# Self-attention Q/K projection moved one tile ahead during the lead-in steps, across the tensor, scalar and vector streams

A Trainium2 kernel in raw Bass, reviewed for correctness before it was run.

## The reference

~~~python
import numpy as np
import jax
import jax.numpy as jnp
def _softmax(x, axis=-1):
    return jax.nn.softmax(x, axis=axis)
def _gelu(x):
    return jax.nn.gelu(x, approximate=True)
def _silu(x):
    return jax.nn.silu(x)
def _sigmoid(x):
    return jax.nn.sigmoid(x)
def _layernorm(x, axis=-1, eps=1e-05):
    m = jnp.mean(x, axis=axis, keepdims=True)
    v = jnp.var(x, axis=axis, keepdims=True)
    return (x - m) / jnp.sqrt(v + eps)
def _scatter_add(tgt, idx, src, axis=0):
    return tgt.at[idx].add(src)
def _segment_sum(src, seg, n):
    return jax.ops.segment_sum(src, seg, n)
kernel_name = 'mk_decoder_postln_d1_seqx_r4_d3a475'
def setup_inputs(seed: int=0):
    np.random.seed(seed)
    _w = jnp.asarray
    def _rec_inputs():
        import jax
        import jax.numpy as jnp
        _rk = jax.random.key(seed)
        x = -0.0002928 + 1 * jax.random.normal(jax.random.fold_in(_rk, 1), (128, 128, 256), jnp.float32)
        _lenS = 128 - jax.random.randint(jax.random.fold_in(_rk, 7), (128,), 0, max(1, 128 // 4) + 1, jnp.int32)
        _lenS2 = 128 - jax.random.randint(jax.random.fold_in(_rk, 8), (128,), 0, max(1, 128 // 4) + 1, jnp.int32)
        _ctx_1024P = jax.random.normal(jax.random.fold_in(_rk, 11), (128, 16, 256), jnp.float32)
        _ctx_1024c = jax.random.dirichlet(jax.random.fold_in(_rk, 511), 0.3 * jnp.ones((16,), jnp.float32), (128, 128))
        _ctx_1024t = jnp.einsum('bsk,bkd->bsd', _ctx_1024c, _ctx_1024P)
        _ctx_1024t = _ctx_1024t * jax.lax.rsqrt(jnp.mean(jnp.square(_ctx_1024t)) + 1e-12) * 0.953939
        ctx_1024 = 4.13588e-05 + 0.999923 * (_ctx_1024t + 0.3 * jax.random.normal(jax.random.fold_in(_rk, 611), (128, 128, 256), jnp.float32))
        return (x, ctx_1024)
    x, ctx_1024 = _rec_inputs()
    def _L0_attn_setup():
        import jax, jax.numpy as jnp
        import numpy as np
        MODEL_DIM = 256
        HEADS = 16
        HEAD_DIM = MODEL_DIM // HEADS
        B, T = (2, 512)
        TB_LEN = 125
        key = jax.random.key(seed)
        ks = jax.random.split(key, 12)
        s = 0.02
        d = MODEL_DIM
        return {'x': jax.random.normal(ks[0], (B, T, d), dtype=jnp.float32), 'Wq': jax.random.normal(ks[1], (d, d), dtype=jnp.float32) * s, 'bq': jnp.zeros((d,), jnp.float32), 'Wk': jax.random.normal(ks[2], (d, d), dtype=jnp.float32) * s, 'bk': jnp.zeros((d,), jnp.float32), 'Wv': jax.random.normal(ks[3], (d, d), dtype=jnp.float32) * s, 'bv': jnp.zeros((d,), jnp.float32), 'Wo': jax.random.normal(ks[4], (d, d), dtype=jnp.float32) * s, 'bo': jnp.zeros((d,), jnp.float32), 'et_gate': jax.random.normal(ks[5], (1, 1, 1), dtype=jnp.float32), 'is_gate': jax.random.normal(ks[6], (1, 1, 1), dtype=jnp.float32), 'time_bias': jnp.linspace(-1.0, 1.0, TB_LEN, dtype=jnp.float32).reshape(1, 1, TB_LEN)}
    _L0_attn_all = _L0_attn_setup()
    _L0_attn_in = {k: v for k, v in _L0_attn_all.items() if k in ('Wq', 'bq', 'Wk', 'bk', 'Wv', 'bv', 'Wo', 'bo', 'et_gate', 'is_gate', 'time_bias')}
    del _L0_attn_all
    def _L0_xattn_setup():
        import jax, jax.numpy as jnp
        import numpy as np
        HIDDEN = 256
        NUM_HEADS = 16
        HEAD_DIM = HIDDEN // NUM_HEADS
        key = jax.random.key(seed)
        k1, k2, k3, k4, k5, k6 = jax.random.split(key, 6)
        B, SQ, SKV = (4, 256, 512)
        s = HIDDEN ** (-0.5)
        return {'xq': jax.random.normal(k1, (B, SQ, HIDDEN), jnp.float32), 'xkv': jax.random.normal(k2, (B, SKV, HIDDEN), jnp.float32), 'Wq': jax.random.normal(k3, (HIDDEN, HIDDEN), jnp.float32) * s, 'Wkv': jax.random.normal(k4, (2 * HIDDEN, HIDDEN), jnp.float32) * s, 'Wout': jax.random.normal(k5, (HIDDEN, HIDDEN), jnp.float32) * s, 'bout': jax.random.normal(k6, (HIDDEN,), jnp.float32) * 0.01}
    _L0_xattn_all = _L0_xattn_setup()
    _L0_xattn_in = {k: v for k, v in _L0_xattn_all.items() if k in ('Wq', 'Wkv', 'Wout', 'bout')}
    del _L0_xattn_all
    def _L0_ffn_setup():
        import jax, jax.numpy as jnp
        import numpy as np
        BLOCK = 16
        _GRID = jnp.array([0.0, 0.5, 1.0, 1.5, 2.0, 3.0, 4.0, 6.0], dtype=jnp.float32)
        _MID = jnp.array([0.25, 0.75, 1.25, 1.75, 2.5, 3.5, 5.0], dtype=jnp.float32)
        def fp4_quant_dequant(x):
            shape = x.shape
            xb = x.reshape(shape[:-1] + (shape[-1] // BLOCK, BLOCK))
            scale = jnp.max(jnp.abs(xb), axis=-1, keepdims=True) / 6.0
            scale = jnp.maximum(scale, jnp.float32(1e-12))
            xn = xb / scale
            idx = jnp.searchsorted(_MID, jnp.abs(xn))
            q = _GRID[idx] * jnp.sign(xn) * scale
            return q.reshape(shape)
        def fp4_linear(x, w):
            xq = fp4_quant_dequant(x)
            wq = fp4_quant_dequant(w)
            return jnp.einsum('bsk,nk->bsn', xq, wq)
        key = jax.random.key(seed)
        k1, k2, k3, k4 = jax.random.split(key, 4)
        H, I = (256, 704)
        x = jax.random.normal(k1, (4, 1024, H), dtype=jnp.float32)
        w_gate = jax.random.normal(k2, (I, H), dtype=jnp.float32) * 0.02
        w_up = jax.random.normal(k3, (I, H), dtype=jnp.float32) * 0.02
        w_down = jax.random.normal(k4, (H, I), dtype=jnp.float32) * 0.02
        return {'x': x, 'w_gate': w_gate, 'w_up': w_up, 'w_down': w_down}
    _L0_ffn_all = _L0_ffn_setup()
    _L0_ffn_in = {k: v for k, v in _L0_ffn_all.items() if k in ('w_gate', 'w_up', 'w_down')}
    del _L0_ffn_all
    return {'x': x, 'ctx_1024': ctx_1024, 'L0_attn_Wq': _L0_attn_in['Wq'], 'L0_attn_bq': _L0_attn_in['bq'], 'L0_attn_Wk': _L0_attn_in['Wk'], 'L0_attn_bk': _L0_attn_in['bk'], 'L0_attn_Wv': _L0_attn_in['Wv'], 'L0_attn_bv': _L0_attn_in['bv'], 'L0_attn_Wo': _L0_attn_in['Wo'], 'L0_attn_bo': _L0_attn_in['bo'], 'L0_attn_et_gate': _L0_attn_in['et_gate'], 'L0_attn_is_gate': _L0_attn_in['is_gate'], 'L0_attn_time_bias': _L0_attn_in['time_bias'], 'L0_xattn_Wq': _L0_xattn_in['Wq'], 'L0_xattn_Wkv': _L0_xattn_in['Wkv'], 'L0_xattn_Wout': _L0_xattn_in['Wout'], 'L0_xattn_bout': _L0_xattn_in['bout'], 'L0_ffn_w_gate': _L0_ffn_in['w_gate'], 'L0_ffn_w_up': _L0_ffn_in['w_up'], 'L0_ffn_w_down': _L0_ffn_in['w_down']}
def reference(x, ctx_1024, L0_attn_Wq, L0_attn_bq, L0_attn_Wk, L0_attn_bk, L0_attn_Wv, L0_attn_bv, L0_attn_Wo, L0_attn_bo, L0_attn_et_gate, L0_attn_is_gate, L0_attn_time_bias, L0_xattn_Wq, L0_xattn_Wkv, L0_xattn_Wout, L0_xattn_bout, L0_ffn_w_gate, L0_ffn_w_up, L0_ffn_w_down):
    import jax
    import jax.numpy as jnp
    def _L0_attn_ref(x, Wq, bq, Wk, bk, Wv, bv, Wo, bo, et_gate, is_gate, time_bias):
        import jax, jax.numpy as jnp
        import numpy as np
        MODEL_DIM = 256
        HEADS = 16
        HEAD_DIM = MODEL_DIM // HEADS
        B, T = (2, 512)
        TB_LEN = 125
        Bb, Tt, D = x.shape
        H, hd = (HEADS, HEAD_DIM)
        Q = (x @ Wq.T + bq).reshape(Bb, Tt, H, hd).transpose(0, 2, 1, 3)
        K = (x @ Wk.T + bk).reshape(Bb, Tt, H, hd).transpose(0, 2, 1, 3)
        V = (x @ Wv.T + bv).reshape(Bb, Tt, H, hd).transpose(0, 2, 1, 3)
        scores = jnp.einsum('bhqd,bhkd->bhqk', Q, K) / jnp.sqrt(jnp.float32(hd))
        pos = jnp.arange(Tt)[None, :] - jnp.arange(Tt)[:, None]
        idx = jnp.clip(pos + TB_LEN // 2, 0, TB_LEN - 1)
        tp = time_bias[:, :, idx]
        tp = jnp.squeeze(tp, axis=1)[None, None]
        scores = scores + jax.nn.sigmoid(et_gate) * tp + is_gate
        attn = jax.nn.softmax(scores, axis=-1)
        context = jnp.matmul(attn, V)
        context = context.transpose(0, 2, 1, 3, 4).reshape(Bb, Tt, D)
        return context @ Wo.T + bo
    def _L0_xattn_ref(xq, xkv, Wq, Wkv, Wout, bout):
        import jax, jax.numpy as jnp
        import numpy as np
        HIDDEN = 256
        NUM_HEADS = 16
        HEAD_DIM = HIDDEN // NUM_HEADS
        B, SQ, H = xq.shape
        SKV = xkv.shape[1]
        scale = HEAD_DIM ** (-0.5)
        q = (xq @ Wq.T).reshape(B, SQ, NUM_HEADS, HEAD_DIM)
        kv = (xkv @ Wkv.T).reshape(B, SKV, 2, NUM_HEADS, HEAD_DIM)
        k, v = (kv[:, :, 0], kv[:, :, 1])
        att = jax.nn.softmax(jnp.einsum('bxhd,byhd->bhxy', q, k) * scale, axis=-1)
        x = jnp.einsum('bhxy,byhd->bxhd', att, v).reshape(B, SQ, H)
        return x @ Wout.T + bout
    def _L0_ffn_ref(x, w_gate, w_up, w_down):
        import jax, jax.numpy as jnp
        import numpy as np
        BLOCK = 16
        _GRID = jnp.array([0.0, 0.5, 1.0, 1.5, 2.0, 3.0, 4.0, 6.0], dtype=jnp.float32)
        _MID = jnp.array([0.25, 0.75, 1.25, 1.75, 2.5, 3.5, 5.0], dtype=jnp.float32)
        def fp4_quant_dequant(x):
            shape = x.shape
            xb = x.reshape(shape[:-1] + (shape[-1] // BLOCK, BLOCK))
            scale = jnp.max(jnp.abs(xb), axis=-1, keepdims=True) / 6.0
            scale = jnp.maximum(scale, jnp.float32(1e-12))
            xn = xb / scale
            idx = jnp.searchsorted(_MID, jnp.abs(xn))
            q = _GRID[idx] * jnp.sign(xn) * scale
            return q.reshape(shape)
        def fp4_linear(x, w):
            xq = fp4_quant_dequant(x)
            wq = fp4_quant_dequant(w)
            return jnp.einsum('bsk,nk->bsn', xq, wq)
        gate = fp4_linear(x, w_gate)
        y = fp4_linear(x, w_up)
        h = jax.nn.silu(gate) * y
        return fp4_linear(h, w_down)
    x = _layernorm(x + _L0_attn_ref(x, L0_attn_Wq, L0_attn_bq, L0_attn_Wk, L0_attn_bk, L0_attn_Wv, L0_attn_bv, L0_attn_Wo, L0_attn_bo, L0_attn_et_gate, L0_attn_is_gate, L0_attn_time_bias), axis=-1)
    x = _layernorm(x + _L0_xattn_ref(x, ctx_1024, L0_xattn_Wq, L0_xattn_Wkv, L0_xattn_Wout, L0_xattn_bout), axis=-1)
    x = _layernorm(x + _L0_ffn_ref(x, L0_ffn_w_gate, L0_ffn_w_up, L0_ffn_w_down), axis=-1)
    return x
_drawn_inputs = setup_inputs
def setup_inputs(seed=0):
    import zlib
    import numpy as np
    out = dict(_drawn_inputs(seed))
    spreads = {'L0_attn_bq': (0.0, 0.8),
     'L0_attn_bk': (0.0, 0.8),
     'L0_attn_bv': (0.0, 0.289),
     'L0_attn_bo': (0.0, 0.1)}
    factors = {'L0_attn_Wq': 8.0,
     'L0_attn_Wk': 8.0,
     'L0_attn_Wv': 6.286,
     'L0_attn_time_bias': 8.0,
     'L0_xattn_bout': 5.937}
    for name, (base, spread) in spreads.items():
        noise = np.random.default_rng([zlib.crc32(name.encode()), seed]).standard_normal(out[name].shape)
        drawn = base * np.exp(spread * noise) if base else spread * noise
        out[name] = jnp.asarray(drawn.astype(out[name].dtype))
    for name, factor in factors.items():
        out[name] = (out[name] * factor).astype(out[name].dtype)
    return out
~~~

## The kernel before

This version passed the check below.

Parts that the change does not touch are left out, as marked.

~~~python
from contextlib import ExitStack
import concourse.bass as bass
from concourse import mybir
ALU = mybir.AluOpType
ACT = mybir.ActivationFunctionType
AX_X = mybir.AxisListType.X
F32 = mybir.dt.float32
F16 = mybir.dt.float16
BF16 = mybir.dt.bfloat16
U32 = mybir.dt.uint32
P = 128
D = 256
KC = D // P
H = 16
HD = D // H
ROWS = 32
GROUPS = P // ROWS
PER_BANK = H // GROUPS
I = 704
IP = 768
IC = IP // P
HALF = I // 2
BLK = 16
LEAD = 3
LAG = H + 1
SCALE = HD ** -0.5
EPS = 1e-5
TINY = 1e-12
NUDGE = 1.0 + 2.0 ** -22
EXPONENT = 0x7F800000
W_SCALE = 16.0
F_SCALE = 64.0
H_BITS = 6
PARTS = ((0, 0), (0, 1), (1, 0))
ROUND_HALF = 1.5 * 2.0 ** 22
SEMS = (
    "weights_in gates_in init_done sig_tanh wq_done wt_filled wt_high wt_split w_high w_split bias_done "
    "xt_in xt_high_a xt_split_a ctx_out qk_a k_a kq_low_a v_ps_a v_a max_ps_a0 max_ps_a1 max_a0 max_a1 seed_a0 seed_a1 mt_ps_a mt_a score_a0 score_a1 exp_a0 exp_a1 "
    "pv_a ct_a tok_a rden_a ctxn_a "
    "x_in att_in mem_in mem_high mem_split y_out cn_ps_o cn_o wo_o res_o xb_o x1 x1_split "
    "xt_ps_b xt_b qk_b k_b kq_low_b v_ps_b v_b max_ps_b0 max_ps_b1 max_b0 max_b1 mt_ps_b mt_b score_b0 score_b1 exp_b0 exp_b1 "
    "pv_b ct_b tok_b rden_b ctxn_b cn_ps_n cn_n wo_n res_n xb_n x2 x2_kept "
# ... lines 43 to 46 left out
def build(nc, xt, x, ctxt, w_self, w_cross, w_ffn, cols, rows_bc, tbias, consts, negsel, out):
    n_a = xt.shape[0] - 1
    n_r = x.shape[0]
    groups = n_a // H
    assert H == 16 and n_a == groups * H
    ctx_dram = nc.dram_tensor("ctx_dram", (H, n_a * P * HD), F32, kind="Internal").ap()
    es = ExitStack()
    with es:
        def sb(name, shape, dt=F32):
            return es.enter_context(nc.sbuf_tensor(name, shape, dt))
        s = {n: es.enter_context(nc.semaphore(n)) for n in SEMS}
        scores = es.enter_context(nc.psum_tensor("scores", [P, GROUPS, 512], F32))
        work = es.enter_context(nc.psum_tensor("work", [P, 4, 512], F32))
# ... lines 60 to 66 left out
        wrecip = sb("wrecip", [P, 3 * IP * KC // BLK])
        wself16 = sb("wself16", [P, 2, 3, KC, D], F16)
        wcross16 = sb("wcross16", [P, 2, 3, KC, D], F16)
        wgu = sb("wgu", [P, 2, KC, 2 * I], F16)
# ... lines 71 to 118 left out
        xt_a = sb("xt_a", [P, KC, P])
        xt16_a = sb("xt16_a", [P, 2, KC, P], F16)
        x_o = sb("x_o", [P, D])
        x1 = sb("x1", [P, D])
# ... lines 123 to 149 left out
        def steps(eng, step):
            def numbers(i):
                return eng.snap(i), eng.snap(i + 1)
            step((0, 1), None, True, True)
            with eng.Fori(1, LAG) as i:
                step(numbers(i), None, False, True)
            step((LAG, LAG + 1), (0, 1), False, True)
            with eng.Fori(LAG + 1, n_a) as i:
                step(numbers(i), numbers(i - LAG), False, False)
            with eng.Fori(n_a - LAG, n_r) as r:
                step(None, numbers(r), False, False)
        def over(first, eng, old):
            def last(name):
                if not first:
                    eng.wait_ge(s[name], old)
            return last
        def ffn_weight(part, f):
            if f < 4:
                return wgu[:, part, f % 2, (f // 2) * I:(f // 2 + 1) * I], I
            return wdn[:, part, 3 * (f - 4):3 * (f - 3), :].rearrange("p c n -> p (c n)"), IP
        fills = [scores[:, 0:2, :], scores[:, 2:4, :], work[:, 0:2, :], work[:, 2:4, :]]
        block = es.enter_context(nc.Block())
        @block.sync
        def _(sp):
# ... lines 174 to 184 left out
            sp.dma_start(mem_t[:, :, :], ctxt[0]).then_inc(s["mem_in"], 16)
            def step(ja, jr, first_a, first_r):
                if jr:
                    r, nr = jr
                    last_r = over(first_r, sp, r)
                    tile = (r & (H - 1)) * groups + ((r >> 4) & (groups - 1))
                    if not first_r:
                        sp.wait_ge(s["y"], r)
                        sp.dma_start(out[r - 1], y_sb[:, :]).then_inc(s["y_out"], 16)
# ... lines 194 to 198 left out
                if ja:
                    i, na = ja
                    sp.wait_ge(s["xt_split_a"], na)
                    sp.dma_start(xt_a[:, :, :], xt[na]).then_inc(s["xt_in"], 16)
                if jr:
# ... lines 204 to 212 left out
        LOADED = 16 * 11
        @block.tensor
        def _(pe):
# ... lines 216 to 231 left out
            pe.wait_ge(s["init_done"], 4)
            def heads_project(bank, w, src_q, src_k, biased):
                for c in range(2 * KC):
                    src = src_q if c < KC else src_k
                    if biased:
                        pe.matmul(bank[:, c * P:(c + 1) * P], qk_bias[:, c * P:(c + 1) * P], ones[:, :],
                                  start=True, stop=False)
                    for kc in range(KC):
                        for n, (x_part, w_part) in enumerate(PARTS):
                            ins = pe.matmul(bank[:, c * P:(c + 1) * P],
                                            w[:, w_part, c // KC, kc, (c % KC) * P:(c % KC + 1) * P],
                                            src[:, x_part, kc, :],
                                            start=(not biased and kc == 0 and n == 0),
                                            stop=(kc == KC - 1 and n == len(PARTS) - 1))
                return ins
            def by_token(bank, lhs, w):
# ... lines 248 to 250 left out
            def by_token_split(bank, lhs, w, chunks, width):
                for c in range(chunks):
                    for n, (x_part, w_part) in enumerate(PARTS):
                        ins = pe.matmul(bank[:, 0:width], lhs[:, x_part, c, :], w(w_part, c),
                                        start=(c == 0 and n == 0), stop=(c == chunks - 1 and n == len(PARTS) - 1))
                return ins
            def head_at(t, group, idx):
                r = slice(ROWS * group, ROWS * (group + 1))
                return t.q[r, :, idx % 2, idx // 2, :], t.k[r, :, idx // 2, :]
            def pass_one(t, pair, biased):
                for g in (2 * pair, 2 * pair + 1):
                    if biased:
                        pe.matmul(scores[:, g, :], ident4[:, :], bias_qk[:, :, :].rearrange("p h n -> p (h n)"),
                                  start=True, stop=False, skip_group_check=True)
                for idx in range(PER_BANK):
                    for g in (2 * pair, 2 * pair + 1):
                        q, k = head_at(t, g, idx)
                        ins = pe.matmul(scores[:, g, idx * P:(idx + 1) * P], q[:, 0, :], k[:, 0, :],
                                        start=not biased and idx == 0, stop=True, skip_group_check=True)
                return ins
            def pass_two(t, pair, seeded):
                for idx in range(PER_BANK):
                    for g in (2 * pair, 2 * pair + 1):
                        q, k = head_at(t, g, idx)
                        for n, (q_part, k_part) in enumerate(PARTS):
                            pe.matmul(scores[:, g, idx * P:(idx + 1) * P], k[:, k_part, :], q[:, q_part, :],
                                      start=not seeded and idx == 0 and n == 0, stop=False, skip_group_check=True)
                for idx in range(PER_BANK):
                    for g in (2 * pair, 2 * pair + 1):
                        ins = pe.matmul(scores[:, g, idx * P:(idx + 1) * P], negsel_b[:, g * PER_BANK + idx, :],
                                        t.mt[:, :], start=False, stop=True, skip_group_check=True)
                return ins
            def attend(t, bank, second_pair=None):
                for h in sorted(range(H), key=lambda h: (h % 8) // 4):
                    c0 = ROWS * (h % 4)
                    idx, g = 2 * (h // 8) + h % 2, (h % 8) // 2
                    if h == 4 and second_pair:
                        second_pair()
                    ins = pe.matmul(bank[c0:c0 + ROWS, (h // 4) * P:(h // 4 + 1) * P], t.v[:, h, :], t.e[:, g, idx, :],
                                    start=True, stop=True)
                return ins
            def turn(bank, src, n):
                for c in range(n):
                    ins = pe.transpose(bank[:, c * P:(c + 1) * P], src[:, c * P:(c + 1) * P], ident[:, :])
                return ins
            def turn_split(bank, src, part, first, n):
                to = bank.bitcast(F16)
                for c in range(n):
                    ins = pe.transpose(to[:, c * P:(c + 1) * P], src[:, part, (first + c) * P:(first + c + 1) * P],
                                       ident16[:, :])
                return ins
            def gate_up(half, gate_bank, up_bank, up_bank_free=None):
                for kind, bank in ((0, gate_bank), (1, up_bank)):
                    if kind and up_bank_free:
                        up_bank_free()
                    at = kind * I + half * HALF
                    ins = by_token_split(bank, xqt16, lambda part, c: wgu[:, part, c, at:at + HALF], KC, HALF)
                    ins.then_inc(s[("gate", "up")[kind] + str(half)], 1)
            def step(ja, jr, first_a, first_r):
                bank = [work[:, n, :] for n in range(4)]
                if ja:
                    i, na = ja
                    last_a = over(first_a, pe, i)
                if jr:
                    r, nr = jr
                    last_r = over(first_r, pe, r)
                if ja:
                    pe.wait_ge(s["xt_split_a"], na)
                    last_a("kq_low_a")
                    if jr:
                        last_r("res_o")
                    heads_project(bank[0], wself16, xt16_a, xt16_a, True).then_inc(s["qk_a"], 1)
                if jr:
                    last_r("xt_c")
                    last_r("res_f")
                    if ja:
                        last_a("ctxn_a")
                    gate_up(0, bank[3], bank[1])
                def project_v_a():
                    last_a("v_a")
                    by_token_split(bank[2], xt16_a, lambda part, c: wself16[:, part, 2, c, :], KC, D)\
                        .then_inc(s["v_ps_a"], 1)
                if ja:
                    if jr:
                        project_v_a()
                    pe.wait_ge(s["k_a"], na)
                if jr:
                    if ja:
                        pe.wait_ge(s["kq_low_a"], na)
                    last_r("x1_split")
                    turn_split(bank[0], x1_16, 0, 0, KC)
                    turn_split(bank[0][:, D // 2:], x1_16, 1, 0, KC).then_inc(s["xt_ps_b"], 1)
                    last_r("exp_b1")
                if ja:
                    last_a("exp_a1")
                    for pair in range(2):
                        pass_one(a, pair, True).then_inc(s["max_ps_a" + str(pair)], 1)
                    if not jr:
                        project_v_a()
                if jr:
# ... lines 351 to 354 left out
                    pe.wait_ge(s["h0"], nr)
                    heads_project(bank[1], wcross16, xt16_b, mem16, False).then_inc(s["qk_b"], 1)
                    pe.wait_ge(s["ct_b"], nr)
                    turn(bank[3], flat(b.ct), 4).then_inc(s["tok_b"], 1)
                if ja:
                    pe.wait_ge(s["max_a1"], na)
                    last_a("ctxn_a")
                    turn(bank[0], flat(a.mx), 1).then_inc(s["mt_ps_a"], 1)
                if jr:
                    def shifts_copied():
                        if ja:
                            pe.wait_ge(s["mt_a"], na)
                    if ja:
                        pe.wait_ge(s["v_a"], na)
                    gate_up(1, bank[2], bank[0], shifts_copied)
                    pe.wait_ge(s["k_b"], nr)
                    if not ja:
                        for pair in range(2):
                            pass_one(b, pair, False).then_inc(s["max_ps_b" + str(pair)], 1)
                    pe.wait_ge(s["ctxn_b"], nr)
                    turn(bank[3], flat(b.ctx), KC).then_inc(s["cn_ps_n"], 1)
                if ja:
                    pe.wait_ge(s["mt_a"], na)
                    pe.wait_ge(s["kq_low_a"], na)
                    pe.wait_ge(s["seed_a0"], na)
                    pass_two(a, 0, True).then_inc(s["score_a0"], 1)
                if jr:
                    pe.wait_ge(s["cn_n"], nr)
                    pe.wait_ge(s["kq_low_b"], nr)
                    by_token(bank[1], nb.cn, wcross[:, 3, :, :]).then_inc(s["wo_n"], 1)
                if ja:
                    pe.wait_ge(s["seed_a1"], na)
                    pass_two(a, 1, True).then_inc(s["score_a1"], 1)
                def project_v():
                    by_token_split(bank[3], mem16, lambda part, c: wcross16[:, part, 2, c, :], KC, D)\
                        .then_inc(s["v_ps_b"], 1)
                def turn_h(part, to):
                    turn_split(to, hq16, part, 0, IC).then_inc(s["ht_ps" + str(part)], 1)
                def turn_att():
                    pe.wait_ge(s["att_in"], nr * 16)
                    turn(bank[2], att, KC).then_inc(s["cn_ps_o"], 1)
                def project_att(to):
                    pe.wait_ge(s["cn_o"], nr)
                    by_token(to, no.cn, wself[:, 3, :, :]).then_inc(s["wo_o"], 1)
                def turn_shifts(to):
                    pe.wait_ge(s["max_b1"], nr)
                    turn(to, flat(b.mx), 1).then_inc(s["mt_ps_b"], 1)
                def turn_x2():
                    pe.wait_ge(s["xq_split"], nr)
                    turn_split(bank[2], xq16, 0, 0, KC)
                    turn_split(bank[2][:, D // 2:], xq16, 1, 0, KC).then_inc(s["xt_ps_c"], 1)
                def down():
                    by_token_split(bank[3], hqt16, lambda part, c: wdn[:, part, c, :], IC, D)\
                        .then_inc(s["down_c"], 1)
                if jr and ja:
                    pe.wait_ge(s["exp_a0"], na)
                    pass_one(b, 0, False).then_inc(s["max_ps_b0"], 1)
                    project_v()
                    pe.wait_ge(s["h1"], nr)
                    turn_att()
                    pe.wait_ge(s["exp_a1"], na)
                    pass_one(b, 1, False).then_inc(s["max_ps_b1"], 1)
                if ja:
                    pe.wait_ge(s["v_a"], na)
                    pe.wait_ge(s["exp_a0"], na)
                    last_a("ct_a")
                    if jr:
                        pe.wait_ge(s["v_b"], nr)
                    attend(a, bank[3], lambda: pe.wait_ge(s["exp_a1"], na)).then_inc(s["pv_a"], 1)
                if jr and ja:
                    pe.wait_ge(s["res_n"], nr)
                    project_att(bank[1])
# ... lines 427 to 432 left out
                    pass_two(b, 0, False).then_inc(s["score_b0"], 1)
                    pe.wait_ge(s["res_o"], nr)
                if ja:
                    pe.wait_ge(s["ct_a"], na)
                    last_a("ctxn_a")
                    turn(bank[1], flat(a.ct), 4).then_inc(s["tok_a"], 1)
                if jr and ja:
                    pe.wait_ge(s["ht1"], nr)
                    down()
                    pass_two(b, 1, False).then_inc(s["score_b1"], 1)
                    turn_x2()
                if not ja:
                    project_v()
                    pe.wait_ge(s["h1"], nr)
# ... lines 447 to 462 left out
        def _(act):
            act.wait_ge(s["weights_in"], LOADED)
            act.activation(sig[:, 0:1], col[:, 0:1], ACT.Tanh, scale=0.5).then_inc(s["sig_tanh"], 1)
            for dst, src in ((wself16, wself), (wcross16, wcross)):
                act.activation(dst[:, 0, :, :, :], src[:, 0:3, :, :], ACT.Copy, scale=W_SCALE).then_inc(s["w_high"], 1)
            for f in range(6):
# ... lines 469 to 473 left out
            act.wait_ge(s["init_done"], 4)
            def copy_heads(t, n, bank, last):
                last("score_" + n + "1")
                for m in range(2):
# ... lines 478 to 495 left out
                act.wait_ge(s["score_" + n + str(pair)], now)
                act.activation(t.e[:, 2 * pair:2 * pair + 2, :, :].rearrange("p g h n -> p (g h n)"),
                               scores[:, 2 * pair:2 * pair + 2, :].rearrange("p g n -> p (g n)"),
                               ACT.Exp, scale=SCALE).then_inc(s["exp_" + n + str(pair)], 1)
            def copy_context(t, n, bank, now, last):
                act.wait_ge(s["pv_" + n], now)
                last("tok_" + n)
                act.activation(flat(t.ct), bank, ACT.Copy).then_inc(s["ct_" + n], 1)
            def copy_normalised(t, n, bank, now, last):
                act.wait_ge(s["cn_ps_" + n], now)
                last("wo_" + n)
                act.activation(flat(t.cn), bank[:, 0:D], ACT.Copy).then_inc(s["cn_" + n], 1)
            def gate_tanh(half, bank, now, last):
                act.wait_ge(s["gate" + str(half)], now)
                last("h" + str(half))
                act.activation(th[:, half, :], bank[:, 0:HALF], ACT.Tanh, scale=0.5 / F_SCALE)\
                   .then_inc(s["tanh" + str(half)], 1)
            def high_of_h(half, now, last):
                act.wait_ge(s["hf" + str(half)], now)
                last("ht_ps0")
                act.activation(hq16[:, 0, half * HALF:(half + 1) * HALF], hq[:, half, :], ACT.Copy)\
                   .then_inc(s["hh" + str(half)], 1)
            act.wait_ge(s["xt_in"], 16)
            act.activation(flat(xt16_a[:, 0, :, :]), flat(xt_a), ACT.Copy).then_inc(s["xt_high_a"], 1)
            act.wait_ge(s["mem_in"], 16)
            act.activation(flat(mem16[:, 0, :, :]), flat(mem_t), ACT.Copy).then_inc(s["mem_high"], 1)
            def step(ja, jr, first_a, first_r):
                bank = [work[:, n, :] for n in range(4)]
                if ja:
                    i, na = ja
                    last_a = over(first_a, act, i)
                    act.wait_ge(s["qk_a"], na)
                    copy_heads(a, "a", bank[0], last_a)
                if jr:
                    r, nr = jr
                    last_r = over(first_r, act, r)
                    gate_tanh(0, bank[3], nr, last_r)
                    act.wait_ge(s["xt_ps_b"], nr)
                    last_r("qk_b")
                    act.activation(xt16_b[:, :, :, :].rearrange("p s c n -> p (s c n)"),
                                   bank[0].bitcast(F16)[:, 0:2 * D], ACT.Copy).then_inc(s["xt_b"], 1)
                    copy_context(b, "b", bank[0], nr, last_r)
                if ja:
                    seed(0, na)
                if jr:
                    act.wait_ge(s["qk_b"], nr)
                    copy_heads(b, "b", bank[1], last_r)
                if ja:
                    copy_shift(a, "a", bank[0], na, last_a)
                    seed(1, na)
                    act.wait_ge(s["v_ps_a"], na)
                    act.wait_ge(s["xt_in"], na * 16 + 16)
                    act.activation(flat(xt16_a[:, 0, :, :]), flat(xt_a), ACT.Copy).then_inc(s["xt_high_a"], 1)
                if jr:
                    gate_tanh(1, bank[2], nr, last_r)
                    copy_normalised(nb, "n", bank[3], nr, last_r)
                    high_of_h(0, nr, last_r)
                def copy_h(part, src):
                    act.wait_ge(s["ht_ps" + str(part)], nr)
                    last_r("down_c")
                    act.activation(flat(hqt16[:, part, :, :]), src.bitcast(F16)[:, 0:IP], ACT.Copy)\
                       .then_inc(s["ht" + str(part)], 1)
                if ja:
                    last_a("pv_a")
                    exponentials(a, "a", 0, na)
                    exponentials(a, "a", 1, na)
                if jr:
                    copy_v(b, "b", bank[3], nr)
                if jr and ja:
                    copy_normalised(no, "o", bank[2], nr, last_r)
                    high_of_h(1, nr, last_r)
                if ja:
                    copy_context(a, "a", bank[3], na, last_a)
                if jr and ja:
                    copy_shift(b, "b", bank[3], nr, last_r)
                    copy_h(0, bank[0])
                    copy_h(1, bank[2])
                if not ja:
                    copy_normalised(no, "o", bank[2], nr, last_r)
                    copy_shift(b, "b", bank[2], nr, last_r)
                def copy_x2():
                    act.wait_ge(s["xt_ps_c"], nr)
                    act.wait_ge(s["up1"], nr)
                    act.activation(xqt16[:, :, :, :].rearrange("p s c n -> p (s c n)"),
                                   bank[2].bitcast(F16)[:, 0:2 * D], ACT.Copy).then_inc(s["xt_c"], 1)
                if jr:
                    act.wait_ge(s["mem_in"], nr * 16 + 16)
                    act.activation(flat(mem16[:, 0, :, :]), flat(mem_t), ACT.Copy).then_inc(s["mem_high"], 1)
                    act.wait_ge(s["pv_b"], nr)
                    if ja:
                        exponentials(b, "b", 0, nr)
                        exponentials(b, "b", 1, nr)
                        copy_x2()
# ... lines 589 to 600 left out
        def _(pool):
# ... lines 602 to 636 left out
            def lows_of_tile(src, dst, high, low, now):
                pool.wait_ge(s[high], now)
                pool.tensor_tensor(dst[:, 1, :, :], src[:, :, :], dst[:, 0, :, :], ALU.subtract).then_inc(s[low], 1)
            lows_of_tile(xt_a, xt16_a, "xt_high_a", "xt_split_a", 1)
            lows_of_tile(mem_t, mem16, "mem_high", "mem_split", 1)
            def step(ja, jr, first_a, first_r):
                if ja:
                    lows_of_tile(xt_a, xt16_a, "xt_high_a", "xt_split_a", ja[1] + 1)
                if not jr:
                    return
                r, nr = jr
                last_r = over(first_r, pool, r)
                links[0] = 0
                at = 0 if first_r else pool.snap(r * per_step[0])
                pool.wait_ge(s["x_in"], nr * 16)
                last_r("res_o")
                pool.tensor_tensor(no.xb[:, :], x_o[:, :], bo_row[:, :], ALU.add).then_inc(s["xb_o"], 1)
                dequantise(0, nr, last_r, at)
# ... lines 655 to 685 left out
        def _(dve):
# ... lines 687 to 691 left out
            def round_blocks(src, nb, f, norm, magic, amax, scale, nudged, recip, at, g=0):
                link(dve.tensor_reduce(amax, src, AX_X, ALU.max, apply_absolute_value=True), at)
                dve.tensor_scalar(scale, amax, 2.0 ** (g - f) / 6.0, TINY * 2 ** g, ALU.mult, ALU.max)
                link(dve.tensor_scalar(nudged, amax, NUDGE / 6.0, NUDGE * TINY * 2 ** f, ALU.mult, ALU.max), at)
                link(dve.reciprocal(recip, nudged), at)
                link(dve.tensor_tensor(blocks(norm), src, spread(recip, nb), ALU.mult), at)
                link(dve.tensor_scalar(magic.bitcast(U32), norm.bitcast(U32), EXPONENT, None, ALU.bitwise_and), at)
                link(dve.tensor_scalar(magic, magic, 1.0, ROUND_HALF, ALU.max, ALU.mult), at)
                return dve.tensor_tensor(norm, norm, magic, ALU.add)
# ... lines 701 to 707 left out
            dve.wait_ge(s["weights_in"], LOADED)
            for n, (dst, src) in enumerate(((wself16, wself), (wcross16, wcross))):
                dve.wait_ge(s["w_high"], n + 1)
                dve.scalar_tensor_tensor(dst[:, 1, :, :, :], src[:, 0:3, :, :], W_SCALE, dst[:, 0, :, :, :],
                                         ALU.mult, ALU.subtract).then_inc(s["w_split"], 1)
            link(dve.tensor_scalar(qk_bias[:, :], qk_row[:, :], W_SCALE, None, ALU.mult), 0)
            link(dve.scalar_tensor_tensor(qk_mid[:, :], qk_row[:, :], W_SCALE, qk_bias[:, :], ALU.mult, ALU.subtract), 0)
            link(dve.tensor_scalar(qk_mid[:, :], qk_mid[:, :], col[:, 3:4], None, ALU.mult), 0)
            link(dve.scalar_tensor_tensor(qk_bias[:, :], qk_bias[:, :], col[:, 2:3], qk_mid[:, :], ALU.mult, ALU.add), 0)
            dve.tensor_scalar(cst[:, 2:4], cst[:, 0:2], 1.0 / W_SCALE, None, ALU.mult)
            dve.tensor_copy(ident16[:, :], ident[:, :])
            dve.tensor_copy(negsel_b[:, :, :], a.e[:, :, :, :].rearrange("p g n k -> p (g n) k"))
            dve.tensor_scalar(ident4[:, :], ident[:, :], 4.0, None, ALU.mult)
            dve.wait_ge(s["sig_tanh"], 1)
            link(dve.tensor_scalar(sig[:, 1:2], sig[:, 0:1], 1.0, 0.5, ALU.add, ALU.mult), 0)
# ... lines 723 to 725 left out
            dve.tensor_copy(bias_qk[:, :, :], four(bfull[:, 0, :]))
            dve.tensor_scalar(bias_kq[:, :], bfull[:, 1, :], 4.0, None, ALU.mult).then_inc(s["bias_done"], 1)
            for f in range(6):
                dve.wait_ge(s["wt_high"], f + 1)
# ... lines 730 to 734 left out
            per_step = [0]
            def low_heads(t, n, bank, now, last):
                dve.wait_ge(s["k_" + n], now)
                last("score_" + n + "1")
# ... lines 739 to 750 left out
            def normalise_context(t, n, bank, now, used):
# ... lines 752 to 756 left out
                dve.tensor_tensor(t.ctx[:, :, :], heads[:, :, 0:HD],
                                  t.rden[:, :].unsqueeze(2).broadcast_to([P, H, HD]), ALU.mult)\
                   .then_inc(s["ctxn_" + n], 1)
            def add_stats(bank, res, t, n, now, scale=None):
                if scale:
                    dve.scalar_tensor_tensor(t.r[:, :], bank[:, 0:D], scale, res[:, :], ALU.mult, ALU.add)\
# ... lines 763 to 772 left out
                dve.wait_ge(s["rstd_" + n], now)
                return dve.tensor_scalar(dst, t.r[:, :], t.mv[:, 0:1], t.rstd[:, 0:1],
                                         ALU.subtract, ALU.mult)
            def gated(half, gate_bank, up_bank, nr, last, at):
                dve.wait_ge(s["tanh" + str(half)], nr)
                last("hq" + str(half))
                link(dve.scalar_tensor_tensor(tg[:, half, :], th[:, half, :], 1.0, gate_bank[:, 0:HALF],
                                              ALU.add, ALU.mult), at)
                dve.wait_ge(s["up" + str(half)], nr)
                dve.tensor_tensor(hh[:, half, :], tg[:, half, :], up_bank[:, 0:HALF], ALU.mult)\
                   .then_inc(s["h" + str(half)], 1)
            def round_gated(half, nr, at):
                dve.wait_ge(s["h" + str(half)], nr)
                round_blocks(blocks(hh[:, half, :]), HALF // BLK, 13, tg[:, half, :], hm[:, half, :],
                             hs[:, half, 0, :], hs[:, half, 1, :], hs[:, half, 2, :], hs[:, half, 3, :], at, H_BITS)\
                    .then_inc(s["rnd" + str(half)], 1)
            def step(ja, jr, first_a, first_r):
                bank = [work[:, n, :] for n in range(4)]
                if ja:
                    i, na = ja
                    last_a = over(first_a, dve, i)
                if jr:
                    r, nr = jr
                    last_r = over(first_r, dve, r)
                    links[0] = 0
                    at = set_up if first_r else dve.snap(r * per_step[0] + set_up)
                if ja:
                    low_heads(a, "a", bank[0], na, last_a)
                if jr:
                    gated(0, bank[3], bank[1], nr, last_r, at)
                def biased_v():
                    dve.wait_ge(s["v_ps_a"], na)
                    last_a("pv_a")
                    dve.scalar_tensor_tensor(a.v[:, :, 0:HD], bank[2][:, 0:D].rearrange("p (h d) -> p h d", h=H),
                                             1.0 / W_SCALE, bv_row[:, :].rearrange("p (h d) -> p h d", h=H),
                                             ALU.mult, ALU.add).then_inc(s["v_a"], 1)
                if ja:
                    if jr:
                        biased_v()
                    maxima(a, "a", na, last_a)
                    if not jr:
                        biased_v()
                def stats_two():
                    dve.wait_ge(s["wo_n"], nr)
                    last_r("xb_n")
                    add_stats(bank[1], nb.xb, nb, "n", nr)
                def norm_two():
                    last_r("x2_kept")
                    normed(x2[:, :], nb, "n", nr).then_inc(s["x2"], 1)
                def quantise_x2():
                    nx = D // BLK
                    dve.wait_ge(s["x2"], nr)
                    last_r("xt_ps_c")
                    link(round_blocks(blocks(x2[:, :]), nx, 0, xn_c[:, :], xm_c[:, :], xs_c[:, 0, :],
                                      xs_c[:, 1, :], xs_c[:, 2, :], xs_c[:, 3, :], at), at)
                    link(dve.tensor_tensor(xn_c[:, :], xn_c[:, :], xm_c[:, :], ALU.subtract), at)
                    dve.tensor_tensor(blocks(xq[:, :]), blocks(xn_c[:, :]), spread(xs_c[:, 1, :], nx), ALU.mult)\
                       .then_inc(s["xq_c"], 1)
                    dve.tensor_tensor(blocks(xq16[:, 0, :]), blocks(xn_c[:, :]), spread(xs_c[:, 1, :], nx), ALU.mult)\
                       .then_inc(s["xq_high"], 1)
                def stats_one(src):
                    dve.wait_ge(s["wo_o"], nr)
                    dve.wait_ge(s["xb_o"], nr)
                    add_stats(src, no.xb, no, "o", nr)
                if jr:
                    round_gated(0, nr, at)
                    normalise_context(b, "b", bank[3], nr, lambda: last_r("cn_ps_n"))
                    low_heads(b, "b", bank[1], nr, last_r)
                    gated(1, bank[2], bank[0], nr, last_r, at)
                    if ja:
# ... lines 843 to 847 left out
                        quantise_x2()
                    else:
                        maxima(b, "b", nr, last_r)
                        round_gated(1, nr, at)
                        stats_two()
                        stats_one(bank[0])
                        norm_two()
                        quantise_x2()
                if ja:
                    def stored():
                        if not first_a:
                            dve.wait_ge(s["ctx_out"], i * 16)
                    normalise_context(a, "a", bank[1], na, stored)
                if jr:
                    dve.wait_ge(s["xb_n"], nr)
                    last_r("x1_split")
                    normed(x1[:, :], no, "o", nr).then_inc(s["x1"], 1)
                    dve.wait_ge(s["xt_ps_b"], nr)
                    normed(x1_16[:, 0, :], no, "o", nr).then_inc(s["x1_high"], 1)
                    dve.wait_ge(s["down_c"], nr)
                    last_r("x2_kept")
                    add_stats(bank[3], x2_f, nf, "f", nr, 1.0 / (F_SCALE * 2 ** H_BITS))
                    if not first_r:
                        dve.wait_ge(s["y_out"], r * 16)
                    normed(y_sb[:, :], nf, "f", nr).then_inc(s["y"], 1)
                    per_step[0] = links[0]
            steps(dve, step)
def kernel(x, ctx_1024, L0_attn_Wq, L0_attn_bq, L0_attn_Wk, L0_attn_bk, L0_attn_Wv, L0_attn_bv, L0_attn_Wo,
           L0_attn_bo, L0_attn_et_gate, L0_attn_is_gate, L0_attn_time_bias, L0_xattn_Wq, L0_xattn_Wkv,
           L0_xattn_Wout, L0_xattn_bout, L0_ffn_w_gate, L0_ffn_w_up, L0_ffn_w_down):
    import numpy as np
    import concourse.bacc as bacc
    from concourse.bass_utils import run_bass_kernel_spmd
    f = np.float32
    x, ctx = np.asarray(x), np.asarray(ctx_1024)
    B = x.shape[0]
    tile0 = np.zeros((1, P, D), f)
    def wide(v):
        return np.ascontiguousarray(v.transpose(0, 2, 1).reshape(len(v), KC, P, P).transpose(0, 2, 1, 3))
    def turned(w):
        return np.asarray(w).T.reshape(KC, P, D).transpose(1, 0, 2)
    order = np.arange(B).reshape(H, B // H).T.reshape(-1)
    x_pad = np.concatenate([x[order]] + [tile0] * LEAD)
    ctx_pad = np.concatenate([tile0, ctx[order]] + [tile0] * LEAD)
    wkv = np.asarray(L0_xattn_Wkv)
    w_self = np.stack([turned(w) for w in (L0_attn_Wq, L0_attn_Wk, L0_attn_Wv, L0_attn_Wo)], axis=1)
    w_cross = np.stack([turned(w) for w in (L0_xattn_Wq, wkv[:D], wkv[D:], L0_xattn_Wout)], axis=1)
    def by_row(w, tiles, width):
        p = np.zeros((tiles * P, width), f)
        p[:w.shape[0], :w.shape[1]] = w
        return p.reshape(tiles, P, width).transpose(1, 0, 2).reshape(P, tiles * width)
    w_ffn = np.concatenate([by_row(np.asarray(L0_ffn_w_gate), IC, D), by_row(np.asarray(L0_ffn_w_up), IC, D),
                            by_row(np.asarray(L0_ffn_w_down), D // P, IP)], axis=1)
# ... lines 901 to 907 left out
    tbl = np.asarray(L0_attn_time_bias).reshape(-1)
    at = np.clip(np.arange(P)[None, :] - np.arange(P)[:, None] + len(tbl) // 2, 0, len(tbl) - 1)
    tbias = np.stack([tbl[at], tbl[at.T]], axis=1)
    consts = np.zeros((P, P + 2), f)
# ... lines 912 to 922 left out
    aps = {n: nc.dram_tensor(n, v.shape, mybir.dt.from_np(v.dtype), kind="ExternalInput").ap()
           for n, v in arrays.items()}
    out = nc.dram_tensor("out", (B + LEAD, P, D), F32, kind="ExternalOutput").ap()
# ... lines 926 to 931 left out
~~~

## The change

In the first seventeen steps only the self-attention half runs, so its chain of projection, head copies, scores and exponentials has nothing to overlap with. The change projects Q and K of the next tile right after the second score pass of the current one. It also splits the next tile's heads into high and low fp16 parts before the step ends. Tile 0 is projected before the loop, the first combined step finds its tile already projected, and later combined steps keep the old order.

~~~diff
--- before.py
+++ after.py
@@ -305,22 +305,24 @@
                         up_bank_free()
                     at = kind * I + half * HALF
                     ins = by_token_split(bank, xqt16, lambda part, c: wgu[:, part, c, at:at + HALF], KC, HALF)
                     ins.then_inc(s[("gate", "up")[kind] + str(half)], 1)
+            def project_qk_a(now):
+                pe.wait_ge(s["xt_split_a"], now)
+                heads_project(work[:, 0, :], wself16, xt16_a, xt16_a, True).then_inc(s["qk_a"], 1)
+            project_qk_a(1)
             def step(ja, jr, first_a, first_r):
                 bank = [work[:, n, :] for n in range(4)]
                 if ja:
                     i, na = ja
                     last_a = over(first_a, pe, i)
                 if jr:
                     r, nr = jr
                     last_r = over(first_r, pe, r)
-                if ja:
-                    pe.wait_ge(s["xt_split_a"], na)
+                if ja and jr and not first_r:
                     last_a("kq_low_a")
-                    if jr:
-                        last_r("res_o")
-                    heads_project(bank[0], wself16, xt16_a, xt16_a, True).then_inc(s["qk_a"], 1)
+                    last_r("res_o")
+                    project_qk_a(na)
                 if jr:
                     last_r("xt_c")
                     last_r("res_f")
                     if ja:
@@ -384,8 +386,10 @@
                     by_token(bank[1], nb.cn, wcross[:, 3, :, :]).then_inc(s["wo_n"], 1)
                 if ja:
                     pe.wait_ge(s["seed_a1"], na)
                     pass_two(a, 1, True).then_inc(s["score_a1"], 1)
+                    if not jr:
+                        project_qk_a(na + 1)
                 def project_v():
                     by_token_split(bank[3], mem16, lambda part, c: wcross16[:, part, 2, c, :], KC, D)\
                         .then_inc(s["v_ps_b"], 1)
                 def turn_h(part, to):
@@ -518,15 +522,18 @@
             act.wait_ge(s["xt_in"], 16)
             act.activation(flat(xt16_a[:, 0, :, :]), flat(xt_a), ACT.Copy).then_inc(s["xt_high_a"], 1)
             act.wait_ge(s["mem_in"], 16)
             act.activation(flat(mem16[:, 0, :, :]), flat(mem_t), ACT.Copy).then_inc(s["mem_high"], 1)
+            act.wait_ge(s["qk_a"], 1)
+            copy_heads(a, "a", work[:, 0, :], lambda name: None)
             def step(ja, jr, first_a, first_r):
                 bank = [work[:, n, :] for n in range(4)]
                 if ja:
                     i, na = ja
                     last_a = over(first_a, act, i)
-                    act.wait_ge(s["qk_a"], na)
-                    copy_heads(a, "a", bank[0], last_a)
+                    if jr and not first_r:
+                        act.wait_ge(s["qk_a"], na)
+                        copy_heads(a, "a", bank[0], last_a)
                 if jr:
                     r, nr = jr
                     last_r = over(first_r, act, r)
                     gate_tanh(0, bank[3], nr, last_r)
@@ -558,8 +565,11 @@
                 if ja:
                     last_a("pv_a")
                     exponentials(a, "a", 0, na)
                     exponentials(a, "a", 1, na)
+                    if not jr:
+                        act.wait_ge(s["qk_a"], na + 1)
+                        copy_heads(a, "a", bank[0], lambda name: act.wait_ge(s[name], na))
                 if jr:
                     copy_v(b, "b", bank[3], nr)
                 if jr and ja:
                     copy_normalised(no, "o", bank[2], nr, last_r)
@@ -795,9 +805,9 @@
                     r, nr = jr
                     last_r = over(first_r, dve, r)
                     links[0] = 0
                     at = set_up if first_r else dve.snap(r * per_step[0] + set_up)
-                if ja:
+                if ja and jr and not first_r:
                     low_heads(a, "a", bank[0], na, last_a)
                 if jr:
                     gated(0, bank[3], bank[1], nr, last_r, at)
                 def biased_v():
@@ -811,8 +821,9 @@
                         biased_v()
                     maxima(a, "a", na, last_a)
                     if not jr:
                         biased_v()
+                        low_heads(a, "a", bank[0], na + 1, lambda name: dve.wait_ge(s[name], na))
                 def stats_two():
                     dve.wait_ge(s["wo_n"], nr)
                     last_r("xb_n")
                     add_stats(bank[1], nb.xb, nb, "n", nr)
@@ -870,8 +881,9 @@
                     if not first_r:
                         dve.wait_ge(s["y_out"], r * 16)
                     normed(y_sb[:, :], nf, "f", nr).then_inc(s["y"], 1)
                     per_step[0] = links[0]
+            low_heads(a, "a", work[:, 0, :], 1, lambda name: None)
             steps(dve, step)
 def kernel(x, ctx_1024, L0_attn_Wq, L0_attn_bq, L0_attn_Wk, L0_attn_bk, L0_attn_Wv, L0_attn_bv, L0_attn_Wo,
            L0_attn_bo, L0_attn_et_gate, L0_attn_is_gate, L0_attn_time_bias, L0_xattn_Wq, L0_xattn_Wkv,
            L0_xattn_Wout, L0_xattn_bout, L0_ffn_w_gate, L0_ffn_w_up, L0_ffn_w_down):
~~~

## The check

The check is the build for the chip, then a run in the instruction-level simulator with its race detector on. The run must end, and the outputs must be finite and agree with the reference within bounds. The ways it can end:

A. it passes
B. a data race: two accesses to the same memory (SBUF, PSUM or DRAM) that nothing orders, a PSUM bank conflict among them
C. a semaphore race: a wait that different increments can meet, or an increment or clear that is not ordered with a wait and can change what the wait sees
D. deadlock or hang: instructions wait on each other for ever, whether the build finds the cycle, the simulator stops, or the run times out
E. NaN or inf turns up in an output or on the way
F. wrong values: finite, but they differ from the reference by more than the check allows
G. a read of memory that was never written or still holds another tile's data, or an access out of bounds
H. the build refuses the kernel: no space, an operand or instruction that the hardware rules do not allow, or a check of the builder such as low-precision accumulation
I. the chip stops the program with an error

## The review, before the run

**Counts.** The lead-in steps are i = 0..16, since `LAG = H + 1` is 17.
- `project_qk_a(1)` handles tile 0. Step i then projects tile i+1 with `project_qk_a(na + 1)`, so `qk_a` reaches 18 after step 16.
- Step 17 has `first_r` true and projects nothing. It needs `k_a` and `kq_low_a` at 18, which are the values step 16 produced.
- Step 18 resumes with `project_qk_a(na)`, na = 19.
- ACT and DVE use the same condition, so all three engines skip and resume on the same trips. Tail steps have `ja` None.

**Bank 0 (`work[:, 0, :]`).** This is the riskiest resource, because the old `last_a("kq_low_a")` no longer guards the lead-in projection.
- Its earlier contents in step i are tile i's Q/K and then the transposed shifts.
- Before `pass_two(a, 0, True)` PE waits `mt_a` na, so ACT has read the shifts. It also waits `kq_low_a` na, so DVE has read the projection, and ACT before it through `k_a`.
- The new projection comes after both waits.
- The next PE write is `turn(bank[0], flat(a.mx), 1)` in step i+1. It follows `max_a1`, which DVE raises after `low_heads` in its order, as before.
- In step 17 the next write is `turn_split(bank[0], x1_16, ...)`, behind `kq_low_a` 18.
- Meanwhile the other engines touch score banks or banks 1, 2 and 3. The Trainium skill's PSUM page forbids two engines in one bank and quadrant at once; no such pair appears.

**`xt16_a`.** ACT rewrites the high part only after `v_ps_a` na, and Pool follows on `xt_high_a`. Tile i's Q/K projection precedes its V projection on PE, so both reads are over. The early projection waits `xt_split_a` na+1. V of tile i+1 then runs later on the same engine, so dropping the wait at step 17 is covered by step 16.

**`xt_a` and the load.** SP issues `xt[na]` in step i after `xt_split_a` na. ACT waits `na * 16 + 16`. The largest tile needed has not changed.

**`a.q`, `a.k`.** The early copies overwrite what `pass_two` of tile i reads. Both `copy_heads` and `low_heads` call `last("score_a1")`, and the new lambdas wait for na, which marks `pass_two(a, 1)` of tile i complete. A wait on i would have been one short. This chain also orders each engine's new write after its own previous write.

**Deadlock, lead-in step i.**
- DVE: maxima, `biased_v`, wait `k_a` na+1, then `normalise_context` na.
- ACT: seeds, next `xt16_a`, exponentials, wait `qk_a` na+1, `copy_heads`, then `copy_context`.
- PE: both passes, `xt_split_a` na+1, projection, then `attend` and the turn.
- The projection needs nothing that DVE or ACT does after its new wait. `attend` needs `v_a` and the exponentials, both issued before those waits.
- `ctxn_a` na arrives later than before, but PE needs only `ctxn_a` i in this step.
- - SP issues the next tile's load in the visible `if ja` block.

**Start.** PE has waited `init_done` before the first projection. ACT has written `xt16_a` before it waits `qk_a` 1. DVE's first `low_heads` stands where step 0 put it, after the weight splits. The no-op lambdas match `first_a`.

**Same-engine hazards.** The VectorE page says the DRAIN after every DVE op does not make a dependent read safe. The ops now adjacent to `low_heads` use other tensors: `a.v` before, the context after. `low_heads` takes no `at`, so link counts should not move.

**Build and numerics.** Offset waits such as `ja[1] + 1` already exist on Pool, and ACT already waits on computed values. Shapes, operands, accumulation flags and sums are unchanged, and no new buffer is read unwritten.

**Least trust.** The omitted bodies of `copy_heads` and `low_heads` deserve the least trust. Another call to `last` or a shared scratch there would matter, but the visible signatures give no sign of one.

Chances: A 89%, B 4%, C 1%, D 3%, E 0.5%, F 1%, G 0.5%, H 0.7%, I 0.3%.
Forecast: A.

## The result

The version passed the check.

## Which parts matter

Each of these was run through the same check:

- the change without its part at lines 317 to 388 (from `if ja:`) of the kernel before: failed with a data race ("PsumBankConflict: PSUM bank conflict (core 0): Activation READ(work) and the earlier PE WRITE(work) both use PSUM bank 4, partitions 0-31, and nothing orders them: the earlier instruction is PE instruction #73 and engine Activation is only synchronized with PE instructions through #64. Two engines may not access one 2048-byte PSUM bank within the same 32-partition quadrant at the same time, reads included and whether or not their bytes overlap (here partitions 0-127 on PE and 0-127 on Activation): the bank is one single-ported RAM per partition and the h")
- the change without its part at lines 527 to 562 (from `act.wait_ge(s["qk_a"], na)`) of the kernel before: failed with a data race ("RaceCondition: Single-core race (core 0) / WRITE(q_a) without proper synchronization with prior op WRITE(q_a) which is Activation instruction #12, but this WRITE is only synchronized with Activation instructions through #10. / Prior Instruction I-1621 : ACT Activation wait:S[qk_a]>=1 out=[dt.float16@q_a_set:[[1024, 128], [1, 256]]] in=[dt.float32@work_set:[[2048, 128], [1, 256]], 0, dt.float32@cst_set+2:[[4, 128], [1, 1]], 0] func=ActivationFunctionType.Copy ")

## Why

The move is safe because all three engines shift the same tiles on the same trips, and because each resource taken earlier is already released at the new place.

**Trip counts.** `LAG = H + 1` is 17, so steps 0 to 16 have no row half.
- The call `project_qk_a(1)` covers tile 0, and step i covers tile i+1 through `project_qk_a(na + 1)`. `qk_a` therefore stands at 18 after step 16.
- Step 17 needs 18 and skips, since `first_r` is true there. Step 18 resumes with na = 19.
- PE, ACT and DVE all test `ja and jr and not first_r`, ACT with `ja` in the enclosing `if`, and all three have a call before the loop. Nothing is projected or copied twice.

**Bank 0 of `work`.** The early projection may overwrite it once the previous Q/K and the transposed shifts have been read.
- PE waits `mt_a` and `kq_low_a` at na before `pass_two(a, 0, True)`, and the projection stands after both passes.
- In the next step, the next write into this bank comes after PE's `k_a` wait and after `max_a1`, or in step 17 after `kq_low_a` at 18.

The first left-out run shows the danger. It keeps `project_qk_a(1)` but restores the old projection inside the step. In step 0 `last_a` does not wait, and `xt_split_a` at 1 is already met, so PE projects tile 0 again while ACT may still be reading it. The tool reported "PSUM bank conflict" between an ACT read and a PE write of `work`, with ACT synchronised only through PE #64 while the write was #73. One projection is 28 matmuls (four column blocks of one bias and six products). A gap of nine therefore fits a write inside the second projection, though the message does not name the tile.

**`a.q` and `a.k`.** ACT may rewrite them for tile i+1 only after the second pass of tile i has read them.
- In the new place ACT has already run `exponentials(a, "a", 1, na)`, which waits for `score_a1` at na. It then waits for `qk_a` at na+1, and the lambda repeats the `score_a1` wait.
- DVE waits for `k_a` at na+1, which lies behind that ACT chain.

The second left-out run keeps the copy before the loop and restores the copy at the top of each step. In step 0 the repeated copy has only `qk_a` at 1, already met, and no `score_a1` wait. The detector reported two unordered writes of `q_a`, the prior one by ACT; the message as printed does not name the later writer, which by the code is ACT's repeated copy. In the full change every later copy is preceded by a `score_a1` wait, so the ACT writes are ordered too.

**Progress.** In a lead-in step DVE reaches its wait on `k_a` at na+1 after `maxima` and `biased_v`. ACT reaches its wait on `qk_a` at na+1 after the seeds, the next `xt16_a` and both exponentials. PE reaches the projection needing `mt_a`, both seeds and `xt_split_a` at na+1. `mt_a` and the seeds are released by work that ACT and DVE place before their own new waits, and `xt_split_a` by Pool, which in these steps waits for ACT's `xt_high_a`, raised before ACT's new wait too, so no cycle forms.

**Not settled.** The DVE parts, the start-up calls and the tests on `first_r` were not left out singly (not run). The lambdas with i in place of na are also not run. No timing is shown, so whether the lead-in got shorter is open.

## On a chip

Nothing shown ran on a chip, and nothing shown gives a time for the lead-in steps. The Trainium skill's PSUM page says that hardware does not arbitrate two engines in one bank and quadrant but raises an error and can corrupt data, so the waits around bank 0 matter there just as much; the detector's pass covers their order, while speed rests on nothing shown.

## The review in hindsight

The forecast was right. The deciding steps were the trip count, with `qk_a` at 18 after step 16 and step 17 skipping, and the bank 0 argument from `mt_a` and `kq_low_a` ahead of `pass_two`. Calling bank 0 the riskiest resource fits the first left-out run, which failed there. The remark that the chain "orders each engine's new write after its own previous write" names the very property that the second left-out run lost.

One remark leaves something out: "A wait on i would have been one short." As a number that is correct, but the lambda is not the only guard. ACT has just run `exponentials(a, "a", 1, na)`, which waits for `score_a1` at na, and DVE's wait on `k_a` at na+1 follows that chain. By the code, an i there would probably have been harmless (not run). The line "no such pair appears" is also given without a list of the accesses, although the bank 0 paragraph carries the part that mattered.

## What to carry to other kernels

When one stage of a pipeline is moved a trip ahead, move it on every engine that takes part and count the semaphore at the seam between the early and the normal trips. A prologue call left beside the old in-loop call repeats the work, and on the first trip the guards on earlier trips are empty: both left-out runs failed with such a pair. Order repeated writes even when one engine other than PE makes both, since the detector reported a write of `q_a` as a race with an earlier ACT write, and by the code the later one is ACT's too.
